# A change to a kernel

A Trainium2 kernel in raw Bass. Each change is traced through the code before it is run; then its result is given, and at the end why.

## The inputs

From the reference program:

~~~python
kernel_name = 'mk_decoder_postln_d4_seqx_r8_01f4f5'
~~~

The reference program's inputs, by name, type and shape:

~~~text
x: float32 [16, 128, 128]
ctx_1024: float32 [16, 128, 128]
mask_BxS2_bk1: bool [16, 128]
mask_BxS2_bk0: bool [16, 128]
L0_attn_Wq: float32 [128, 1024]
L0_attn_bq: float32 [1024]
L0_attn_Wkv: float32 [128, 256]
L0_attn_bkv: float32 [256]
L0_attn_Wo: float32 [1024, 128]
L0_xattn_Wq: float32 [128, 128]
L0_xattn_bq: float32 [128]
L0_xattn_Wk: float32 [128, 128]
L0_xattn_bk: float32 [128]
L0_xattn_Wv: float32 [128, 128]
L0_xattn_bv: float32 [128]
L0_xattn_Wo: float32 [128, 128]
L0_xattn_bo: float32 [128]
L0_ffn_router_w: float32 [8, 128]
L0_ffn_gate_w: float32 [8, 128, 256]
L0_ffn_gate_b: float32 [8, 256]
L0_ffn_up_w: float32 [8, 128, 256]
L0_ffn_up_b: float32 [8, 256]
L0_ffn_down_w: float32 [8, 256, 128]
L0_ffn_down_b: float32 [8, 128]
L1_attn_qkv_w: float32 [128, 384]
L1_attn_qkv_b: float32 [384]
L1_attn_proj_w: float32 [128, 128]
L1_attn_proj_b: float32 [128]
L1_attn_rel_bias: float32 [127, 16]
L1_xattn_Wq: float32 [128, 128]
L1_xattn_bq: float32 [128]
L1_xattn_Wk: float32 [128, 128]
L1_xattn_bk: float32 [128]
L1_xattn_Wv: float32 [128, 128]
L1_xattn_bv: float32 [128]
L1_xattn_Wo: float32 [128, 128]
L1_xattn_bo: float32 [128]
L1_ffn_We: float32 [8, 128, 128]
L1_ffn_be: float32 [8, 128]
L1_ffn_Wg: float32 [128, 8]
L1_ffn_bg: float32 [8]
L2_attn_W_Q: float32 [128, 128]
L2_attn_W_K: float32 [128, 128]
L2_attn_W_V: float32 [128, 128]
L2_attn_W_O: float32 [128, 128]
L2_xattn_Wq: float32 [128, 1024]
L2_xattn_Wkv: float32 [128, 2048]
L2_xattn_Wo: float32 [1024, 128]
L2_xattn_bo: float32 [128]
L2_ffn_w_gate: float32 [384, 128]
L2_ffn_w_up: float32 [384, 128]
L2_ffn_w_down: float32 [128, 384]
L3_attn_Wq: float32 [128, 128]
L3_attn_Wk: float32 [128, 128]
L3_attn_Wv: float32 [128, 128]
L3_attn_Wo: float32 [128, 128]
L3_xattn_g1: float32 [128]
L3_xattn_b1: float32 [128]
L3_xattn_g2: float32 [128]
L3_xattn_b2: float32 [128]
L3_xattn_Wq: float32 [128, 1024]
L3_xattn_Wkv: float32 [128, 2048]
L3_xattn_Wout: float32 [1024, 128]
L3_ffn_ln_gamma: float32 [128]
L3_ffn_ln_beta: float32 [128]
L3_ffn_fc1_q: int32 [128, 512]
L3_ffn_fc1_scales: float32 [1, 512]
L3_ffn_fc1_bias: float32 [512]
L3_ffn_fc2_q: int32 [512, 128]
L3_ffn_fc2_scales: float32 [4, 128]
L3_ffn_fc2_bias: float32 [128]
~~~

## The kernel

This version passes the check below. Parts that the changes do not touch are left out, as marked.

~~~python
from contextlib import ExitStack
import numpy as np
import concourse.bass as bass
from concourse import mybir
F32 = mybir.dt.float32
BF16 = mybir.dt.bfloat16
I32 = mybir.dt.int32
U8 = mybir.dt.uint8
ALU = mybir.AluOpType
ACT = mybir.ActivationFunctionType
AX = mybir.AxisListType
B, S, D = 16, 128, 128
G = 4
NIT = B // G
P = 128
EPS = 1e-5
NEG = -1e30
MAGIC = 1.5 * 2.0 ** 23
NE = 8
WINDOW = 64
EARLY = {
# ... lines 22 to 29 stand in the diff
    "ffn": [],
}
UNITS = {"mqa": 2, "h8": 4, "h8r": 4, "moe": 8, "lin": 2, "h64c": 4, "h64m": 8, "ffn": 2}
SOFTMAX = ("mqa", "h8", "h8r", "h64m", "h64c")
STAGES = {
    "scores": tuple(UNITS),
    "negmax": ("mqa", "h8", "h8r", "h64m"),
# ... lines 37 to 39 left out
    "silu": ("moe", "ffn"),
    "gate": ("moe",),
    "second": SOFTMAX + ("moe", "ffn"),
    "pt_act": ("h64m",),
    "pt_dve": ("mqa", "h8", "h8r", "h64c"),
    "acc": ("moe", "lin", "ffn"),
    "values": SOFTMAX,
}
class Layer:
    def __init__(self, name, kind, mask=None, ctx=False, bias=False, out_bias=False):
        self.name, self.kind, self.mask, self.ctx, self.bias, self.out_bias = name, kind, mask, ctx, bias, out_bias
LOOP_A = [
    Layer("L0_attn", "mqa", mask="causal"),
    Layer("L0_xattn", "h8", mask="causal", ctx=True, bias=True, out_bias=True),
    Layer("L0_ffn", "moe"),
    Layer("L1_attn", "h8", mask="relpos", bias=True, out_bias=True),
    Layer("L1_xattn", "h8", ctx=True, bias=True, out_bias=True),
    Layer("L1_ffn", "lin"),
    Layer("L2_attn", "h8r", mask="causal"),
    Layer("L2_xattn", "h64c", ctx=True, out_bias=True),
]
LOOP_C = [
    Layer("L3_attn", "h8r", mask="causal"),
# ... lines 63 to 65 left out
class Plan:
    def __init__(self, layers):
        self.layers = layers
        self.steps = [(L, b) for L in range(len(layers)) for b in range(G)]
        self.units, self.first, self.last = [], [], []
        for s, (L, b) in enumerate(self.steps):
            self.first.append(len(self.units))
            self.units += [(s, i) for i in range(UNITS[layers[L].kind])]
            self.last.append(len(self.units) - 1)
        self.n = len(self.units)
# ... lines 76 to 82 stand in the diff
        for n in self.slots():
            self.uses += self.early.get(n, [])
            for part, s in self.after.get(n, []):
                if part == 0 and self.kind(s) in SOFTMAX:
                    self.uses.append((s, "y", "dve"))
                if part == self.turn_part(s):
                    self.uses.append((s, "xT", "act"))
        self.at = {(s, name): u for u, (s, name, _) in enumerate(self.uses)}
# ... lines 91 to 94 left out
    def kind(self, s):
        return self.layer(s).kind
# ... lines 97 to 101 left out
    def turn_part(self, s):
        return None if self.next_kind(s) is None else 2 if self.affine_next(s) else 1
# ... lines 104 to 107 left out
        return sum(self.kind(s) in STAGES[stage] for s, _ in self.units[:n + 1])
# ... lines 109 to 112 left out
def over(ap, n):
    return ap.unsqueeze(1).to_broadcast([ap.shape[0], n, ap.shape[1]])
def along(ap, n):
    return ap.unsqueeze(2).to_broadcast([ap.shape[0], ap.shape[1], n])
def quantised_ffn(nc, sb, sem, scope, w, w_in, dram, cols, state, state_t, ident, neg_half, banks, q_in, fc1_q, fc2_q):
# ... lines 118 to 145 left out
    with nc.Block() as block:
        @block.sync
        def _(sp):
            sp.dma_start(wq[:, :, :].rearrange("p c d -> p (c d)"), dram["L2_ffn"]).then_inc(w_in["L2_ffn"], 16)
            for layer in LOOP_C:
                sp.dma_start(w[layer.name][:, :], dram[layer.name]).then_inc(w_in[layer.name], 16)
            sp.dma_start(fc1_q[:, :], dram["fc1_q"]).then_inc(q_in, 16)
            sp.dma_start(fc2_q[:, :], dram["fc2_q"]).then_inc(q_in, 16)
        @block.vector
        def _(dve):
            done = [0]
            def link(op):
                done[0] += 1
                op.then_inc(chain_dve, 1)
                dve.wait_ge(chain_dve, done[0])
# ... lines 161 to 180 left out
            dve.tensor_tensor(rounded, rounded, along(bscale[:, :], 32), ALU.mult).then_inc(wq_ready, 1)
# ... lines 182 to 213 left out
            for g in range(4):
# ... lines 215 to 217 left out
                dve.tensor_tensor(R[:, sl, :], heads_view(banks[u % 8][:, :], 4), state[:, sl, :], ALU.add).then_inc(down_taken, 1)
# ... lines 219 to 225 left out
                dve.tensor_scalar(ve[:, sl], mv[:, sl, 1], EPS, None, ALU.add).then_inc(var_ready, 1)
# ... lines 227 to 232 left out
        def _(pool):
            for k in range(3):
                pool.wait_ge(max_part, k + 1)
                pool.partition_all_reduce(gmax[:, k:k + 1], pmax[:, k:k + 1], P, bass.bass_isa.ReduceOp.max).then_inc(max_all, 1)
            pool.wait_ge(scale_ready, UP + 1)
            for c in range(FC):
                up = hid[:, FC + c, :]
                pool.tensor_scalar(up, up, inv[:, UP:UP + 1], MAGIC, ALU.mult, ALU.add).then_inc(up_chain, 1)
                pool.wait_ge(up_chain, c + 1)
                pool.tensor_scalar(up, up, -MAGIC, scl[:, UP:UP + 1], ALU.add, ALU.mult).then_inc(up_ready, 1)
            for k in range(3, 5):
                pool.wait_ge(max_part, k + 1)
                pool.partition_all_reduce(gmax[:, k:k + 1], pmax[:, k:k + 1], P, bass.bass_isa.ReduceOp.max).then_inc(max_all, 1)
            for g in range(4):
                pool.wait_ge(var_ready, g + 1)
                pool.tensor_tensor(rstd[:, 4 * g:4 * g + 4], ve[:, 4 * g:4 * g + 4], neg_half[:, :], ALU.pow).then_inc(rstd_ready, 1)
        @block.tensor
        def _(pe):
            pe.wait_ge(wq_ready, 1)
            for u in range(N_W):
                for j in range(3):
                    mm = pe.transpose(banks[u][:, j * P:(j + 1) * P], wr[:, 3 * u + j, :], ident)
                mm.then_inc(bank_full, 1)
            pe.wait_ge(xq_ready, 1)
            for t in range(N_X):
                for j in range(4):
                    mm = pe.transpose(banks[N_W + t][:, j * P:(j + 1) * P], xq[:, 4 * t + j, :], ident)
                mm.then_inc(bank_full, 1)
            pe.wait_ge(bank_taken, N_W + N_X)
            for k in range(N_H):
                u = N_W + N_X + k
                if u >= N_W + N_X + 1:
                    pe.wait_ge(bank_taken, max(u - 7, N_W + N_X))
                pe.matmul(banks[u % 8][:, :], wt[:, k // 4, :], xqt[:, (k % 4) * 512:(k % 4 + 1) * 512], start=True, stop=True).then_inc(bank_full, 1)
            pe.wait_ge(prod_ready, FC)
            pe.wait_ge(bank_taken, N_W + N_X + N_H)
            for g in range(4):
                u = N_W + N_X + N_H + g
                for j in range(4):
                    t = 4 * g + j
                    for c in range(FC):
                        mm = pe.matmul(banks[u % 8][:, j * D:(j + 1) * D], hid[:, c, t * S:(t + 1) * S], wt[:, 6 + c, :], start=c == 0, stop=c == FC - 1)
                mm.then_inc(bank_full, 1)
            for g in range(4):
                u = N_W + N_X + N_H + 4 + g
                pe.wait_ge(x_ready, g + 1)
                for j in range(4):
                    mm = pe.transpose(banks[u % 8][:, j * S:(j + 1) * S], state[:, 4 * g + j, :], ident)
                mm.then_inc(bank_full, 1)
        @block.scalar
        def _(act):
            for u in range(N_W):
                act.wait_ge(bank_full, u + 1)
                act.activation(wt[:, 3 * u:3 * u + 3, :], heads_view(banks[u][:, 0:3 * P], 3), ACT.Copy).then_inc(bank_taken, 1)
            for t in range(N_X):
                act.wait_ge(bank_full, N_W + t + 1)
                act.activation(xqt[:, t * 512:(t + 1) * 512], banks[N_W + t][:, :], ACT.Copy).then_inc(bank_taken, 1)
            for k in range(N_H):
                u = N_W + N_X + k
                act.wait_ge(bank_full, u + 1)
                act.activation(hid[:, k // 4, (k % 4) * 512:(k % 4 + 1) * 512], banks[u % 8][:, :], ACT.Copy).then_inc(bank_taken, 1)
            for c in range(FC):
                act.wait_ge(gate_ready, c + 1)
                act.activation(sig[:, c, :], hid[:, c, :], ACT.Sigmoid).then_inc(sig_ready, 1)
            for g in range(4):
                u = N_W + N_X + N_H + 4 + g
                act.wait_ge(bank_full, u + 1)
                act.activation(state_t[:, 4 * g:4 * g + 4, :], heads_view(banks[u % 8][:, :], 4), ACT.Copy).then_inc(bank_taken, 1)
def decoder_kernel(nc, dram, out, cols):
    ctx = ExitStack()
    with ctx:
        def sb(name, shape, dt=F32, scope=ctx):
            return scope.enter_context(nc.sbuf_tensor(name, shape, dt))
        def sem(name):
            return ctx.enter_context(nc.semaphore(name))
        def part(tensor, pack, name):
            a, n = cols[pack][name]
            return tensor[:, a:a + n]
        w_in = {k: sem(f"w_in_{k}") for k in cols}
        body_names = ["x_in", "xt_in", "ctx_in", "mask_in", "x_out",
                      "proj_ready",
                      "proj_by_act", "proj_by_dve",
                      "masked",
                      "rope_ready",
# ... lines 317 to 324 left out
        sems = {n: sem("body_" + n) for n in body_names}
# ... lines 326 to 328 left out
        score_bank = [ctx.enter_context(nc.psum_tensor(f"score_bank{i}", [P, 512], F32)) for i in range(3)]
        second_bank = [ctx.enter_context(nc.psum_tensor(f"second_bank{i}", [P, 512], F32)) for i in range(2)]
        value_bank = ctx.enter_context(nc.psum_tensor("value_bank", [P, 512], F32))
        proj_bank = [ctx.enter_context(nc.psum_tensor(f"proj_bank{i}", [P, 512], F32)) for i in range(2)]
# ... lines 333 to 339 stand in the diff
        causal_b = sb("causal_b", [P, 4, P], BF16)
        neg_half = sb("neg_half", [P, G])
        state = sb("state", [P, B, D])
        def run_loop(tag, plan, w, scope, last_loop, state_t=None):
            X = sb(tag + "x", [P, G, D], scope=scope)
# ... lines 345 to 352 left out
            PT = sb(tag + "probs_t", [P, 2, 512], scope=scope)
# ... lines 354 to 357 left out
            QK = sb(tag + "qk", [P, 2, 2, S], scope=scope)
            RT2 = sb(tag + "rt", [P, 2, 2, S], scope=scope)
            Qg = sb(tag + "qg", [P, 2, 4, S], scope=scope)
            Km = sb(tag + "km", [P, 2, 4, S], scope=scope)
            Vm = sb(tag + "vm", [P, 2, 4, D], scope=scope)
# ... lines 363 to 378 left out
            else:
# ... lines 380 to 383 left out
                mask_u8 = sb(tag + "mask_u8", [P, G, S], U8, scope=scope)
                clip_hi = sb(tag + "clip_hi", [P, G, S], scope=scope)
                lg = sb(tag + "lg", [P, G, NE], scope=scope)
# ... lines 387 to 395 stand in the diff
                winv = sb(tag + "winv", [P, G], scope=scope)
# ... lines 397 to 402 stand in the diff
                    pool.memset(Qz[64:128, :, :, 0, :], 0.0)
            iters = nc.Fori(0, NIT)
            it = iters.__enter__()
            names = [plan.layers[L].name for L, _ in plan.steps]
            def used(eng, s, name):
# ... lines 408 to 410 left out
            def after_reader(eng, s, name):
                eng.wait_ge(*used(eng, s, name))
            def state_t_ready(eng, s):
                if s < G:
                    if last_loop:
                        eng.wait_ge(sems["state_in_act"], 1)
                    else:
                        eng.wait_ge(sems["xt_in"], 16)
                else:
                    after_reader(eng, s - G, "xT")
            def state_ready(eng, s):
                if s < G:
                    if last_loop:
                        eng.wait_ge(sems["state_in_dve"], 1)
                    else:
                        eng.wait_ge(sems["x_in"], 16)
                else:
                    eng.wait_ge(sems["x_ready"], s - G + 1)
            def weights(eng, s):
                eng.wait_ge(w_in[names[s]], 16)
            def W(s, name):
                return part(w[names[s]], names[s], name)
            def out_before(n):
                k = 1 if last_loop else 0
                for m in range(min(n, plan.n)):
                    s, i, kind, _ = plan.unit(m)
# ... lines 437 to 440 left out
            with nc.Block() as block:
                @block.sync
                def _(sp):
                    if last_loop:
                        sp.dma_start(CX[:, :, :].rearrange("p a n -> p (a n)"), dram["ctx"][bass.ds(it, 1)].rearrange("a p n -> p (a n)")).then_inc(sems["ctx_in"], 16)
                        sp.dma_start(mask_u8[:, :, :].rearrange("p a n -> p (a n)"), dram["mask_bk0"][bass.ds(it, 1)].rearrange("a n -> (a n)").partition_broadcast(P)).then_inc(sems["mask_in"], 16)
                        for b in range(G):
                            sp.wait_ge(sems["x_ready"], (len(plan.layers) - 1) * G + b + 1)
                            sp.dma_start(out[bass.ds(it * G + b, 1)].rearrange("a p d -> p (a d)"), X[:, b, :]).then_inc(sems["x_out"], 16)
                        sp.wait_ge(sems["x_out"], 16 * G)
                    else:
                        sp.dma_start(XT[:, :, :].rearrange("p a n -> p (a n)"), dram["xT"][bass.ds(it, 1)].rearrange("a p n -> p (a n)")).then_inc(sems["xt_in"], 16)
                        sp.dma_start(X[:, :, :].rearrange("p a n -> p (a n)"), dram["x"][bass.ds(it, 1)].rearrange("a p n -> p (a n)")).then_inc(sems["x_in"], 16)
                        sp.dma_start(CT[:, :, :].rearrange("p a n -> p (a n)"), dram["ctxT"][bass.ds(it, 1)].rearrange("a p n -> p (a n)")).then_inc(sems["ctx_in"], 16)
                        sp.dma_start(mask_u8[:, :, :].rearrange("p a n -> p (a n)"), dram["mask_bk1"][bass.ds(it, 1)].rearrange("a n -> (a n)").partition_broadcast(P)).then_inc(sems["mask_in"], 16)
                @block.tensor
                def _(pe):
# ... lines 458 to 462 left out
                    def project(s, name):
# ... lines 464 to 491 left out
                        elif kind == "h64c":
# ... lines 493 to 500 left out
                            if name[0] == "v":
                                mm = pe.matmul(bank[:, :], CT[:, b, :], W(s, "Wv")[:, half * 512:(half + 1) * 512], start=True, stop=True)
                        else:
                            after_reader(pe, s - G, "xT")
                            i = int(name[1])
                            if name[0] == "q":
                                for j in range(4):
                                    c = 4 * i + j
                                    mm = pe.matmul(bank[:, j * S:(j + 1) * S], W(s, "Wq")[:, c * P:(c + 1) * P], KV[:, b, 1, :], start=True, stop=True)
                            elif name[0] == "k":
                                for j in range(2):
                                    c = 2 * i + j
                                    mm = pe.matmul(bank[:, j * 256:(j + 1) * 256], W(s, "Wk")[:, c * P:(c + 1) * P],
                                                   KV[:, b, :, :].rearrange("p a k -> p (a k)"), start=True, stop=True)
                            else:
                                mm = pe.matmul(bank[:, :], KV[:, b, i // 2, :], W(s, "Wv")[:, (i % 2) * 512:(i % 2 + 1) * 512], start=True, stop=True)
                        mm.then_inc(sems["proj_ready"], 1)
                    def scores(n):
                        s, i, kind, b = plan.unit(n)
                        bank = score_bank[n % 3]
                        if n >= 3:
                            k3 = plan.unit(n - 3)[2]
                            done = {"moe": ("gate_done", "gate"), "lin": ("acc_done", "acc"), "ffn": ("silu_done", "silu"),
                                    "h64c": ("clip_done", "clip")}.get(k3, ("exp_done", "exp"))
                            pe.wait_ge(sems[done[0]], plan.count(done[1], n - 3))
                        if i == 0:
# ... lines 527 to 533 stand in the diff
                                if b == 0:
                                    weights(pe, s)
                                state_t_ready(pe, s)
                        mask = plan.layer(s).mask
                        if mask == "causal":
# ... lines 539 to 541 left out
                        elif mask == "relpos":
                            pe.matmul(bank[:, :], ident, W(s, "relpos")[:, i * 512:(i + 1) * 512], start=True, stop=False)
# ... lines 544 to 546 left out
                        elif kind in ("h8", "h8r"):
                            mm = pe.matmul(bank[:, :], Qg[:, s % 2, i, :], Km[:, s % 2, :, :].rearrange("p j k -> p (j k)"), start=mask is None, stop=True)
# ... lines 549 to 554 left out
                        elif kind == "moe":
                            for j in range(4):
                                c = (2 * i + j % 2) * P
                                mm = pe.matmul(bank[:, j * S:(j + 1) * S], W(s, "gate_w" if j < 2 else "up_w")[:, c:c + P], XT[:, b, :], start=True, stop=True)
# ... lines 559 to 565 left out
                    def second(n):
# ... lines 567 to 576 left out
                        if kind in SOFTMAX:
                            pe.wait_ge(sems["norm_done"], plan.count("norm", n))
                            for j in range(4):
                                mm = pe.transpose(bank[:, j * S:(j + 1) * S], Pb[:, n % 3, j * S:(j + 1) * S], ident)
                        elif kind == "moe":
                            pe.wait_ge(sems["gate_done"], plan.count("gate", n))
                            for j in range(2):
                                c = (2 * i + j) * D
                                mm = pe.matmul(bank[:, 0:D], H[:, n % 3, j, :], W(s, "down_w")[:, c:c + D], start=j == 0, stop=j == 1)
# ... lines 586 to 590 left out
                    def values(n):
# ... lines 592 to 597 left out
                        if outs:
                            pe.wait_ge(sems["out_taken"], outs)
                        pt = PT[:, n % 2, :]
                        if kind == "mqa":
# ... lines 602 to 608 stand in the diff
                                mm = pe.matmul(value_bank[64 * (j % 2):64 * (j % 2) + 64, (j // 2) * S:(j // 2 + 1) * S],
                                               V64[:, s % 2, 0, h * 64:(h + 1) * 64], pt[:, j * S:(j + 1) * S], start=True, stop=True)
                        else:
                            for c in range(2):
                                for j in range(2):
                                    h = 2 * i + j
                                    mm = pe.matmul(value_bank[64 * j:64 * j + 64, 0:S], V64[:, s % 2, c, h * 64:(h + 1) * 64],
                                                   pt[:, (2 * j + c) * S:(2 * j + c + 1) * S], start=c == 0, stop=c == 1)
                        mm.then_inc(sems["values_ready"], 1)
                    def output(s):
                        bank = open_use(s, "y")
                        pe.wait_ge(sems["out_taken"], out_before(plan.last[s] + 1))
                        chunks = 1 if plan.kind(s) in ("h8", "h8r") else 8
                        for c in range(chunks):
                            mm = pe.matmul(bank[:, 0:D], OT[:, s % 2, c, :], W(s, "Wo")[:, c * D:(c + 1) * D], start=c == 0, stop=c == chunks - 1)
                        mm.then_inc(sems["proj_ready"], 1)
                    def turn(s):
                        b = plan.steps[s][1]
                        bank = open_use(s, "xT")
                        if plan.affine_next(s):
                            pe.wait_ge(sems["norm2_ready"], 1 + sum(plan.affine_next(t) for t in range(s)))
                            mm = pe.transpose(bank[:, 0:S], LH[:, b, :], ident)
                        else:
                            pe.wait_ge(sems["x_ready"], s + 1)
                            mm = pe.transpose(bank[:, 0:S], X[:, b, :], ident)
                        mm.then_inc(sems["proj_ready"], 1)
                    if last_loop:
                        pe.wait_ge(sems["ctx_norm"], 1)
                        for b in range(G):
                            mm = pe.transpose(value_bank[:, b * S:(b + 1) * S], CX[:, b, :], ident)
                        mm.then_inc(sems["values_ready"], 1)
                    for n in plan.slots():
                        for s, name, _ in plan.early.get(n, []):
# ... lines 642 to 648 left out
                        for p, s in plan.after.get(n, []):
                            if p == 0 and plan.kind(s) in SOFTMAX:
                                output(s)
                            if p == plan.turn_part(s):
                                turn(s)
                @block.scalar
                def _(act):
                    def take(s, name):
                        kind, b = plan.kind(s), plan.steps[s][1]
                        u = plan.at[s, name]
                        bank = proj_bank[u % 2]
                        act.wait_ge(sems["proj_ready"], u + 1)
                        if name == "qk":
# ... lines 662 to 668 stand in the diff
                                op = act.activation(Qz[64 * j:64 * j + 64, s % 2, 4 * half:4 * half + 4, j, :],
                                                    heads_view(bank[64 * j:64 * j + 64, :], 4), ACT.Copy, scale=0.125)
                        elif name[0] == "v":
                            i = int(name[1])
                            op = act.activation(V64[:, s % 2, i // 2, (i % 2) * 512:(i % 2 + 1) * 512], bank[:, :], ACT.Copy)
                        else:
                            to = plan.next_kind(s)
                            if to == "h64m":
                                if b == 0:
                                    act.wait_ge(w_in["L3_xattn"], 16)
                                g, e = (part(w["L3_xattn"], "L3_xattn", k) for k in ("g2", "b2"))
                                op = act.activation(KV[:, b, 1, :], bank[:, 0:S], ACT.Identity, scale=g, bias=e)
                            elif to == "ffn":
                                if b == 0:
                                    act.wait_ge(w_in["L3_ffn"], 16)
                                g, e = (part(w["L3_ffn"], "L3_ffn", k) for k in ("gamma", "beta"))
                                op = act.activation(XT[:, b, :], bank[:, 0:S], ACT.Identity, scale=g, bias=e)
# ... lines 686 to 688 left out
                    def front(n):
                        s, i, kind, b = plan.unit(n)
                        if kind in SOFTMAX:
# ... lines 692 to 696 left out
                            for j in range(heads):
# ... lines 698 to 700 left out
                                else:
                                    op = act.activation(p, score_bank[n % 3][:, j * width:(j + 1) * width], ACT.Exp,
                                                        bias=negmax[:, n % 4, j:j + 1], accum_out=rsum[:, n % 4, j:j + 1])
                            op.then_inc(sems["exp_done"], 1)
                        elif kind == "moe":
# ... lines 706 to 708 left out
                            for j in range(2):
                                op = act.activation(HS[:, n % 3, j, :], score_bank[n % 3][:, j * S:(j + 1) * S], ACT.Silu,
                                                    bias=W(s, "gate_b")[:, 2 * i + j:2 * i + j + 1])
                            op.then_inc(sems["silu_done"], 1)
                        elif kind == "ffn":
                            act.wait_ge(sems["scores_ready"], n + 1)
                            for j in range(2):
                                op = act.activation(H[:, n % 3, j, :], score_bank[n % 3][:, j * S:(j + 1) * S], ACT.Silu,
                                                    bias=W(s, "fc1_b")[:, 2 * i + j:2 * i + j + 1])
# ... lines 718 to 742 left out
                    def route(s):
# ... lines 744 to 746 left out
                        act.activation(lexp[:, b, :], lg[:, b, :], ACT.Exp, bias=lmax[:, b:b + 1], accum_out=lsum[:, b:b + 1]).then_inc(sems["route_exp"], 1)
                    if last_loop:
# ... lines 749 to 751 left out
                        act.activation(KV[:, :, 0, :], heads_view(value_bank[:, :], G), ACT.Identity,
                                       scale=part(w["L3_xattn"], "L3_xattn", "g1"), bias=part(w["L3_xattn"], "L3_xattn", "b1")).then_inc(sems["out_taken"], 1)
# ... lines 754 to 769 left out
                def _(dve):
                    chain = [0]
                    def link(op):
                        chain[0] += 1
                        op.then_inc(sems["chain_dve"], 1)
                        dve.wait_ge(sems["chain_dve"], chain[0])
                    def take(s, name):
# ... lines 777 to 783 left out
                        elif kind == "mqa":
                            dve.scalar_tensor_tensor(K8[:, s % 3, :], bank[:, 0:S], D ** -0.5, kpe[:, :], ALU.mult, ALU.add)
                            op = dve.tensor_copy(V8[:, s % 3, :], bank[:, S:2 * S])
                        elif name == "qk":
                            if b == 0:
                                weights(dve, s)
                            dve.tensor_tensor(QK[:, s % 2, :, :], heads_view(bank[:, 0:2 * S], 2), over(W(s, "cos"), 2), ALU.mult)
                            op = dve.tensor_tensor(RT2[:, s % 2, :, :], heads_view(bank[:, 2 * S:4 * S], 2), over(W(s, "sin"), 2), ALU.mult)
                        elif name == "v":
                            op = dve.tensor_tensor(Vm[:, s % 2, :, :], over(bank[:, 0:D], 4), value_pick, ALU.mult)
                        elif name == "router":
                            if b == 0:
                                weights(dve, s)
                            if kind == "lin":
                                op = dve.tensor_tensor(lg[:, b, :], bank[:, 0:NE], W(s, "bg"), ALU.add)
                            else:
                                op = dve.tensor_copy(lg[:, b, :], bank[:, 0:NE])
# ... lines 801 to 803 left out
                            op = dve.tensor_copy(K64[:, s % 2, n * i:n * i + n, :], heads_view(bank[:, :], n))
                        elif name[0] == "v":
                            i = int(name[1])
                            op = dve.tensor_copy(V64[:, s % 2, i // 2, (i % 2) * 512:(i % 2 + 1) * 512], bank[:, :])
# ... lines 808 to 814 stand in the diff
                            choose(s)
                    def choose(s):
# ... lines 817 to 834 stand in the diff
                        s, i, kind, b = plan.unit(n)
                        bank = score_bank[n % 3]
                        if kind in STAGES["negmax"]:
                            heads = 2 if kind == "h64m" else 4
                            dve.wait_ge(sems["scores_ready"], n + 1)
                            dve.tensor_reduce(negmax[:, n % 4, 0:heads], heads_view(bank[:, :], heads), axis=AX.X, op=ALU.max, negate=True).then_inc(sems["negmax_ready"], 1)
                        elif kind == "h64c":
# ... lines 842 to 844 left out
                            dve.scalar_tensor_tensor(heads_view(Pb[:, n % 3, :], 4), heads_view(bank[:, :], 4), -5.0, over(clip_hi[:, b, :], 4),
                                                     ALU.max, ALU.min).then_inc(sems["clip_done"], 1)
                        elif kind == "moe":
                            dve.wait_ge(sems["silu_done"], plan.count("silu", n))
                            for j in range(2):
                                op = dve.scalar_tensor_tensor(H[:, n % 3, j, :], bank[:, (2 + j) * S:(3 + j) * S], W(s, "up_b")[:, 2 * i + j:2 * i + j + 1],
                                                              HS[:, n % 3, j, :], ALU.add, ALU.mult)
                            op.then_inc(sems["gate_done"], 1)
                    def inverse(n):
                        s, i, kind, b = plan.unit(n)
                        if kind in SOFTMAX:
                            heads = 2 if kind == "h64m" else 4
                            dve.wait_ge(sems["exp_done"], plan.count("exp", n))
                            dve.reciprocal(rinv[:, n % 4, 0:heads], rsum[:, n % 4, 0:heads]).then_inc(sems["rsum_ready"], 1)
                    def back(n):
# ... lines 860 to 864 left out
                        elif kind in STAGES["acc"]:
                            k = plan.count("acc", n)
                            if i == 0:
                                dve.wait_ge(sems["acc_start"], 1 + sum(plan.kind(t) in STAGES["acc"] for t in range(s)))
# ... lines 869 to 883 left out
                    def add_and_stats(s):
                        b, kind = plan.steps[s][1], plan.kind(s)
                        if kind in SOFTMAX:
                            u = plan.at[s, "y"]
                            if plan.layer(s).out_bias:
                                dve.wait_ge(sems["resid_ready"], 1 + sum(plan.layer(t).out_bias for t in range(s)))
# ... lines 890 to 892 left out
                            dve.tensor_tensor(R[:, b, :], proj_bank[u % 2][:, 0:D], (XR if plan.layer(s).out_bias else X)[:, b, :], ALU.add).then_inc(sems["proj_by_dve"], 1)
                            after_reader(dve, s, "y")
                        else:
                            dve.wait_ge(sems["acc_done"], plan.count("acc", plan.last[s]))
                        link(dve.bn_stats(st6[:, b, :], R[:, b, :]))
                        link(dve.bn_aggr(mv[:, b, :], st6[:, b, :]))
                        dve.tensor_scalar(ve[:, b:b + 1], mv[:, b, 1:2], EPS, None, ALU.add).then_inc(sems["var_ready"], 1)
                    def normalise(s):
# ... lines 901 to 905 left out
                        dve.tensor_scalar(to, R[:, b, :], mv[:, b, 0:1], rstd[:, b:b + 1], ALU.subtract, ALU.mult).then_inc(sems["x_ready"], 1)
                        if plan.affine_next(s):
# ... lines 908 to 910 left out
                            dve.tensor_scalar(ve2[:, b:b + 1], mv2[:, b, 1:2], EPS, None, ALU.add).then_inc(sems["stat2_ready"], 1)
                    def normalise_again(s):
                        b = plan.steps[s][1]
                        dve.wait_ge(sems["rstd2_ready"], 1 + sum(plan.affine_next(t) for t in range(s)))
                        dve.tensor_scalar(LH[:, b, :], X[:, b, :], mv2[:, b, 0:1], rstd2[:, b:b + 1], ALU.subtract, ALU.mult).then_inc(sems["norm2_ready"], 1)
                    if last_loop:
                        dve.tensor_copy(X[:, :, :], state[:, bass.ds(it * G, G), :]).then_inc(sems["state_in_dve"], 1)
# ... lines 918 to 924 left out
                        dve.tensor_scalar(ve2[:, :], mv2[:, :, 1], EPS, None, ALU.add).then_inc(sems["ctx_stats"], 1)
# ... lines 926 to 934 left out
                    else:
                        dve.wait_ge(sems["mask_in"], 16)
                        dve.tensor_scalar(clip_hi[:, :, :], mask_u8[:, :, :], 10.0, -5.0, ALU.mult, ALU.add).then_inc(sems["keymask_ready"], 1)
# ... lines 938 to 954 left out
                @block.gpsimd
                def _(pool):
                    chain = [0]
                    def link(op):
                        chain[0] += 1
                        op.then_inc(sems["chain_pool"], 1)
                        pool.wait_ge(sems["chain_pool"], chain[0])
                    def spread(s):
                        if plan.kind(s) == "h8r":
                            pool.wait_ge(sems["rope_ready"], 1 + sum(plan.kind(t) == "h8r" for t in range(s)))
# ... lines 965 to 971 stand in the diff
                            weights(pool, s)
                        state_ready(pool, s)
                        pool.tensor_tensor(XR[:, b, :], X[:, b, :], W(s, "bo"), ALU.add).then_inc(sems["resid_ready"], 1)
                    def start_sum(s):
# ... lines 976 to 979 left out
                        if kind == "ffn":
                            link(pool.tensor_tensor(R[:, b, :], X[:, b, :], half_b2[:, :], ALU.add))
                            pool.tensor_tensor(R[:, b, :], R[:, b, :], X[:, b, :], ALU.add).then_inc(sems["acc_start"], 1)
                            return
                        pool.wait_ge(sems["route_ready"], 1 + sum(plan.kind(t) in ("moe", "lin") for t in range(s)))
                        sums = sum(plan.kind(t) in STAGES["acc"] for t in range(s))
                        if sums:
                            pool.wait_ge(sems["acc_start"], sums)
                        link(pool.tensor_tensor(eb[:, :, :], heads_view(W(s, "be"), NE), along(gatew[:, b, :], D), ALU.mult))
                        link(pool.tensor_tensor(eb[:, 0:4, :], eb[:, 0:4, :], eb[:, 4:8, :], ALU.add))
                        link(pool.tensor_tensor(eb[:, 0:2, :], eb[:, 0:2, :], eb[:, 2:4, :], ALU.add))
                        link(pool.tensor_tensor(eb[:, 0, :], eb[:, 0, :], eb[:, 1, :], ALU.add))
                        pool.tensor_tensor(R[:, b, :], X[:, b, :], eb[:, 0, :], ALU.add).then_inc(sems["acc_start"], 1)
                    def probabilities(n):
                        s, i, kind, b = plan.unit(n)
                        if kind in SOFTMAX:
# ... lines 996 to 998 left out
                            pool.tensor_tensor(p, p, along(rinv[:, n % 4, 0:heads], 512 // heads), ALU.mult).then_inc(sems["norm_done"], 1)
# ... lines 1000 to 1002 left out
                    for n in plan.slots():
# ... lines 1004 to 1016 left out
                        for p, s in plan.after.get(n, []):
# ... lines 1018 to 1021 left out
                            if p == 1 and plan.affine_next(s):
                                pool.wait_ge(sems["stat2_ready"], 1 + sum(plan.affine_next(t) for t in range(s)))
# ... lines 1024 to 1027 left out
        with ExitStack() as scope:
# ... lines 1029 to 1033 left out
            with nc.Block() as block:
                @block.sync
                def _(sp):
                    sp.dma_start(const[:, :], dram["const"]).then_inc(w_in["const"], 16)
                    for layer in LOOP_A:
                        sp.dma_start(w[layer.name][:, :], dram[layer.name]).then_inc(w_in[layer.name], 16)
                @block.vector
                def _(dve):
                    dve.wait_ge(w_in["const"], 16)
                    dve.tensor_copy(ident_b[:, :], ident)
                    dve.tensor_copy(causal_b[:, :, :], over(part(const, "const", "causal"), 4))
                @block.gpsimd
                def _(pool):
                    pool.memset(neg_half[:, :], -0.5)
                    pool.wait_ge(w_in["const"], 16)
                    pool.wait_ge(w_in["L0_attn"], 16)
                    pe_t = part(const, "const", "pe")
                    pool.tensor_tensor(qpe[:, :, :], over(pe_t, 8), along(part(w["L0_attn"], "L0_attn", "bq"), S), ALU.add)
                    pool.tensor_scalar(kpe[:, :], pe_t, part(w["L0_attn"], "L0_attn", "bkv")[:, 0:1], D ** -0.5, ALU.add, ALU.mult)
            run_loop("a_", Plan(LOOP_A), w, scope, False)
        with ExitStack() as scope:
# ... lines 1055 to 1064 left out
            with ExitStack() as own:
                quantised_ffn(nc, sb, sem, own, w, w_in, dram, cols, state, state_t, ident, neg_half,
                              score_bank + second_bank + [value_bank] + proj_bank, q_in, fc1_q, fc2_q)
            with nc.Block() as block:
                @block.vector
                def _(dve):
                    dve.wait_ge(w_in["L3_ffn"], 16)
                    dve.wait_ge(q_in, 32)
                    ffn = w["L3_ffn"]
                    dve.scalar_tensor_tensor(fc1[:, :], fc1_q[:, :], -128.0, part(ffn, "L3_ffn", "fc1_s"), ALU.add, ALU.mult)
                    dve.scalar_tensor_tensor(fc2[:, :, :].rearrange("p c d -> p (c d)"), fc2_q[:, :], -128.0, part(ffn, "L3_ffn", "fc2_s"), ALU.add, ALU.mult)
                    dve.tensor_scalar(half_b2[:, :], part(ffn, "L3_ffn", "fc2_b"), 0.5, None, ALU.mult)
            run_loop("c_", Plan(LOOP_C), w, scope, True, state_t)
def rope_tables():
    f = np.float32
    pos = np.arange(S, dtype=f)
    freq2 = (f(1.0) / f(10000.0) ** (np.arange(0, 8, 2, dtype=f) / f(8))).astype(f)
    freq3 = (f(10000.0) ** (-np.arange(0, 8, 2, dtype=f) / f(8))).astype(f)
    a2 = (freq2[np.arange(8) % 4][:, None] * pos[None, :]).astype(f)
    a3 = (freq3[np.arange(8) // 2][:, None] * pos[None, :]).astype(f)
    sign2 = np.where(np.arange(8) < 4, -1, 1).astype(f)[:, None]
    sign3 = np.where(np.arange(8) % 2 == 0, -1, 1).astype(f)[:, None]
    rows = lambda a: np.tile(a.astype(f), (16, 1))
    return rows(np.cos(a2)), rows(np.sin(a2) * sign2), rows(np.cos(a3)), rows(np.sin(a3) * sign3)
# ... lines 1089 to 1096 stand in the diff
    pos = np.arange(S, dtype=f)[:, None]
# ... lines 1098 to 1104 stand in the diff
    def row(v):
        return np.broadcast_to(v.reshape(1, -1), (P, v.size))
    def chunks(m):
        return m.reshape(-1, P, m.shape[1]).transpose(1, 0, 2).reshape(P, -1)
    def padded(m, n):
        return np.concatenate([m, np.zeros((P, n - m.shape[1]), m.dtype)], axis=1)
    cos2, sin2, cos3, sin3 = rope_tables()
    d = np.arange(P)
    turn2, turn3 = d // 8 * 8 + (d % 8 + 4) % 8, d ^ 1
    rel = np.arange(WINDOW)[:, None] - np.arange(WINDOW)[None, :] + WINDOW - 1
    relpos = np.full((S, 16, S), NEG, np.float32)
    for k in range(0, S, WINDOW):
        relpos[k:k + WINDOW, :, k:k + WINDOW] = i["L1_attn_rel_bias"][rel].transpose(0, 2, 1)
    packs = {"const": constants()}
    packs["L0_attn"] = [("Wq", i["L0_attn_Wq"]), ("Wkv", i["L0_attn_Wkv"]), ("Wo", chunks(i["L0_attn_Wo"])),
                        ("bq", column(i["L0_attn_bq"])), ("bkv", column(i["L0_attn_bkv"]))]
    for n in ("L0_xattn", "L1_xattn"):
        packs[n] = [(k, i[f"{n}_{k}"]) for k in ("Wq", "Wk", "Wv", "Wo")] + [(k, column(i[f"{n}_{k}"])) for k in ("bq", "bk", "bv")] + [("bo", row(i[f"{n}_bo"]))]
    packs["L0_ffn"] = [("Wr", padded(i["L0_ffn_router_w"].T, 64)),
                       ("gate_w", i["L0_ffn_gate_w"].transpose(1, 0, 2).reshape(P, -1)), ("up_w", i["L0_ffn_up_w"].transpose(1, 0, 2).reshape(P, -1)),
                       ("down_w", chunks(i["L0_ffn_down_w"].reshape(-1, D))),
                       ("gate_b", column(i["L0_ffn_gate_b"].reshape(-1))), ("up_b", column(i["L0_ffn_up_b"].reshape(-1))), ("be", row(i["L0_ffn_down_b"]))]
# ... lines 1127 to 1133 stand in the diff
        packs[n] = [("Wq", wq), ("Wk", wk), ("Wv", wv), ("Wo", wo), ("Wq_turned", wq[:, turned]), ("Wk_turned", wk[:, turned]), ("cos", c), ("sin", s)]
    packs["L2_xattn"] = [("Wq", i["L2_xattn_Wq"]), ("Wk", i["L2_xattn_Wkv"][:, :1024]), ("Wv", i["L2_xattn_Wkv"][:, 1024:]), ("Wo", chunks(i["L2_xattn_Wo"])),
                         ("bo", row(i["L2_xattn_bo"]))]
    packs["L2_ffn"] = [("gate", chunks(i["L2_ffn_w_gate"])), ("up", chunks(i["L2_ffn_w_up"])), ("down", i["L2_ffn_w_down"])]
# ... lines 1138 to 1142 left out
def kernel(**inputs):
    import concourse.bacc as bacc
    from concourse.bass_utils import run_bass_kernel_spmd
    i = {k: np.asarray(v) for k, v in inputs.items()}
    packs = laid_out(i)
    arrays, cols = {}, {}
    for name, parts in packs.items():
# ... lines 1150 to 1153 left out
        arrays[name] = np.ascontiguousarray(np.concatenate([a for _, a in parts], axis=1))
    tokens = lambda a: np.ascontiguousarray(a.reshape(NIT, G, S, D).transpose(0, 2, 1, 3).reshape(NIT, P, G * D))
    widths = lambda a: np.ascontiguousarray(a.reshape(NIT, G, S, D).transpose(0, 3, 1, 2).reshape(NIT, P, G * S))
# ... lines 1157 to 1171 left out
~~~

## The check

Each version is built for the chip and then run in the instruction-level simulator with its race detector on. The run must end, and the outputs must be finite and agree with the reference within bounds. A version can fail by a data race, a semaphore race, a deadlock, NaN or inf, wrong values, a read of memory that it has not written, or a refusal by the build. The simulator fills memory that was never written with NaN and refuses most reads of bytes that still belong to an earlier tile. The race detector takes semaphore waits and drains, with what follows from them, as order. Queue order serves between TensorE's matmuls and transposes, except in the row-tile case below; on another engine it does not order a compute instruction's write after an earlier compute instruction's read, whatever the distance. It also counts as data races, when nothing orders them, two engines on one PSUM bank and 32-partition quadrant, reads included; two matmuls from different row tiles of one tiling mode into one bank and quadrant; and two Pool instructions in which different Q7 cores both read or both write the same 16 partitions, the cores being counted from each operand's start partition. A wait on an engine's compute instruction covers its earlier compute instructions. Most reads of SBUF or PSUM bytes last written under another tensor's name are refused, padding included.

## Change 1, to the kernel above

~~~diff
--- before.py
+++ after.py
@@ -22,8 +22,8 @@
     "mqa": [("q0", 3, "dve"), ("q1", 3, "dve"), ("kv", 3, "dve")],
     "h8": [("qk", 3, "act"), ("v", 3, "dve")],
     "h8r": [("qk", 3, "dve"), ("v", 3, "dve")],
-    "moe": [("router", 3, "dve")],
-    "lin": [("router", 3, "dve")],
+    "moe": [("router", 24, "dve")],
+    "lin": [("router", 24, "dve")],
     "h64c": [("q0", 5, "act"), ("q1", 5, "act"), ("k0", 4, "dve"), ("k1", 4, "dve"), ("v0", 3, "act"), ("v1", 3, "dve")],
     "h64m": [("q0", 7, "act"), ("q1", 7, "act"), ("k0", 6, "dve"), ("k1", 6, "dve"), ("k2", 5, "dve"), ("k3", 5, "dve"),
              ("v0", 4, "act"), ("v1", 4, "dve"), ("v2", 3, "act"), ("v3", 3, "dve")],
@@ -76,7 +76,8 @@
         self.early, self.after = {}, {}
         for s in range(len(self.steps)):
             for name, ahead, eng in EARLY[self.kind(s)]:
-                self.early.setdefault(max(self.first[s] - ahead, -3), []).append((s, name, eng))
+                made = self.last[s - G] + 3 + self.turn_part(s - G) if s >= G else -3
+                self.early.setdefault(max(self.first[s] - ahead, made), []).append((s, name, eng))
             for part in range(3):
                 self.after.setdefault(self.last[s] + 2 + part, []).append((part, s))
         self.uses = []
@@ -333,7 +334,6 @@
         const = sb("const", [P, sum(n for _, n in cols["const"].values())])
         ident = part(const, "const", "ident")
         head_scale = part(const, "const", "group")
-        head_pick = part(const, "const", "pick")
         value_pick = part(const, "const", "vpick").rearrange("p (j d) -> p j d", j=4)
         lower = part(const, "const", "lower").rearrange("p (i j) -> p i j", i=NE)
         ident_b = sb("ident_b", [P, P], BF16)
@@ -387,9 +387,7 @@
                 lmax = sb(tag + "lmax", [P, G], scope=scope)
                 lexp = sb(tag + "lexp", [P, G, NE], scope=scope)
                 lsum = sb(tag + "lsum", [P, G], scope=scope)
-                linv = sb(tag + "linv", [P, G], scope=scope)
-                beat = sb(tag + "beat", [P, G, NE, NE], scope=scope)
-                tie = sb(tag + "tie", [P, G, NE, NE], scope=scope)
+                beat = sb(tag + "beat", [P, G, NE, 2, NE], scope=scope)
                 rank = sb(tag + "rank", [P, G, NE], scope=scope)
                 pick = sb(tag + "pick", [P, G, NE], scope=scope)
                 wsum = sb(tag + "wsum", [P, G], scope=scope)
@@ -397,6 +395,9 @@
                 gatew = sb(tag + "gatew", [P, G, NE], scope=scope)
                 eb = sb(tag + "eb", [P, NE, D], scope=scope)
             with nc.Block() as block:
+                @block.vector
+                def _(dve):
+                    dve.memset(Km[:, :, :, :], 0.0)
                 @block.gpsimd
                 def _(pool):
                     pool.memset(Qz[0:64, :, :, 1, :], 0.0)
@@ -527,7 +528,7 @@
                             for name, _, _ in EARLY[kind]:
                                 after_reader(pe, s, name)
                             if kind in ("h8", "h8r"):
-                                pe.wait_ge(sems["masked"], 2 * (1 + sum(plan.kind(t) in ("h8", "h8r") for t in range(s))))
+                                pe.wait_ge(sems["masked"], (1 + sum(plan.kind(t) in ("h8", "h8r") for t in range(s))))
                             if kind == "h64m" and b == 0:
                                 pe.wait_ge(sems["keymask_ready"], 1)
                             if kind == "ffn":
@@ -602,7 +603,7 @@
                             mm = pe.matmul(value_bank[:, :], V8[:, s % 3, :], pt, start=True, stop=True)
                         elif kind in ("h8", "h8r"):
                             for j in range(4):
-                                mm = pe.matmul(value_bank[32 * i:32 * i + 32, 0:S], Vm[:, s % 2, j, 32 * i:32 * i + 32], pt[:, j * S:(j + 1) * S], start=j == 0, stop=j == 3)
+                                mm = pe.matmul(value_bank[32 * j:32 * j + 32, 0:S], Vm[:, s % 2, i, 32 * j:32 * j + 32], pt[:, j * S:(j + 1) * S], start=i == 0, stop=i == 3)
                         elif kind == "h64c":
                             for j in range(4):
                                 h = 4 * i + j
@@ -662,7 +663,9 @@
                             if b == 0:
                                 weights(act, s)
                             act.activation(QK[:, s % 2, 0, :], bank[:, 0:S], ACT.Identity, bias=W(s, "bq"))
-                            op = act.activation(QK[:, s % 2, 1, :], bank[:, S:2 * S], ACT.Identity, bias=W(s, "bk"))
+                            for j in range(4):
+                                rows = slice(32 * j, 32 * j + 32)
+                                op = act.activation(Km[rows, s % 2, j, :], bank[rows, S:2 * S], ACT.Identity, bias=W(s, "bk")[rows, :])
                         elif name[0] == "q":
                             half = int(name[1])
                             for j in range(2):
@@ -808,7 +811,10 @@
                         op.then_inc(sems["proj_by_dve"], 1)
                         if name == "qk":
                             after_reader(dve, s, name)
-                            dve.tensor_tensor(QK[:, s % 2, :, :], QK[:, s % 2, :, :], RT2[:, s % 2, :, :], ALU.add).then_inc(sems["rope_ready"], 1)
+                            for j in range(4):
+                                rows = slice(32 * j, 32 * j + 32)
+                                dve.tensor_tensor(Km[rows, s % 2, j, :], QK[rows, s % 2, 1, :], RT2[rows, s % 2, 1, :], ALU.add)
+                            dve.tensor_tensor(QK[:, s % 2, 0, :], QK[:, s % 2, 0, :], RT2[:, s % 2, 0, :], ALU.add).then_inc(sems["rope_ready"], 1)
                         if name == "router":
                             after_reader(dve, s, name)
                             dve.tensor_reduce(lmax[:, b:b + 1], lg[:, b, :], axis=AX.X, op=ALU.max, negate=True).then_inc(sems["logits_ready"], 1)
@@ -817,18 +823,15 @@
                         b, kind = plan.steps[s][1], plan.kind(s)
                         k = 1 + sum(plan.kind(t) in ("moe", "lin") for t in range(s))
                         mine, other = along(lg[:, b, :], NE), over(lg[:, b, :], NE)
-                        dve.tensor_tensor(beat[:, b, :, :], other, mine, ALU.is_gt)
-                        link(dve.tensor_tensor(tie[:, b, :, :], other, mine, ALU.is_equal))
-                        link(dve.tensor_tensor(tie[:, b, :, :], tie[:, b, :, :], lower, ALU.mult))
-                        link(dve.tensor_tensor(beat[:, b, :, :], beat[:, b, :, :], tie[:, b, :, :], ALU.add))
-                        link(dve.tensor_reduce(rank[:, b, :], beat[:, b, :, :], axis=AX.X, op=ALU.add))
-                        link(dve.tensor_scalar(pick[:, b, :], rank[:, b, :], 2.0, None, ALU.is_lt))
+                        dve.tensor_tensor(beat[:, b, :, 0, :], other, mine, ALU.is_gt)
+                        link(dve.tensor_tensor(beat[:, b, :, 1, :], other, mine, ALU.is_equal))
+                        link(dve.tensor_tensor(beat[:, b, :, 1, :], beat[:, b, :, 1, :], lower, ALU.mult))
+                        link(dve.tensor_reduce(rank[:, b, :], beat[:, b, :, :, :].rearrange("p i a j -> p i (a j)"), axis=AX.X, op=ALU.add))
                         dve.wait_ge(sems["route_exp"], k)
-                        link(dve.reciprocal(linv[:, b:b + 1], lsum[:, b:b + 1]))
-                        link(dve.scalar_tensor_tensor(pick[:, b, :], lexp[:, b, :], linv[:, b:b + 1], pick[:, b, :], ALU.mult, ALU.mult))
+                        link(dve.scalar_tensor_tensor(pick[:, b, :], rank[:, b, :], 2.0, lexp[:, b, :], ALU.is_lt, ALU.mult))
                         link(dve.tensor_reduce(wsum[:, b:b + 1], pick[:, b, :], axis=AX.X, op=ALU.add))
                         if kind == "moe":
-                            link(dve.tensor_scalar(wsum[:, b:b + 1], wsum[:, b:b + 1], 1e-9, None, ALU.add))
+                            link(dve.scalar_tensor_tensor(wsum[:, b:b + 1], lsum[:, b:b + 1], 1e-9, wsum[:, b:b + 1], ALU.mult, ALU.add))
                         link(dve.reciprocal(winv[:, b:b + 1], wsum[:, b:b + 1]))
                         dve.tensor_scalar(gatew[:, b, :], pick[:, b, :], winv[:, b:b + 1], None, ALU.mult).then_inc(sems["route_ready"], 1)
                     def front(n):
@@ -965,7 +968,6 @@
                         else:
                             after_reader(pool, s, "qk")
                         pool.tensor_tensor(Qg[:, s % 2, :, :], over(QK[:, s % 2, 0, :], 4), along(head_scale, S), ALU.mult).then_inc(sems["masked"], 1)
-                        pool.tensor_tensor(Km[:, s % 2, :, :], over(QK[:, s % 2, 1, :], 4), along(head_pick, S), ALU.mult).then_inc(sems["masked"], 1)
                     def residual(s):
                         b = plan.steps[s][1]
                         if b == 0:
@@ -1089,8 +1091,8 @@
 def constants():
     f = np.float32
     p = np.arange(P)
-    group = np.where(p[:, None] // 32 == np.arange(4)[None, :], f(1.0 / np.sqrt(f(8.0))), 0).astype(f)
     pick = (p[:, None] % 32 // 8 == np.arange(4)[None, :]).astype(f)
+    group = np.where(pick > 0, f(1.0 / np.sqrt(f(8.0))), f(0))
     vpick = np.broadcast_to(pick.T.reshape(1, 4 * P), (P, 4 * P))
     lower = np.broadcast_to(np.tril(np.ones((NE, NE), f), -1).reshape(1, NE * NE), (P, NE * NE))
     causal = np.where(np.tril(np.ones((S, S), bool)), 0, NEG).astype(f)
@@ -1098,7 +1100,7 @@
     ang = pos * np.exp(f(-np.log(10000.0)) * np.arange(0, D, 2, dtype=f) / f(D))[None, :]
     pe = np.zeros((S, D), f)
     pe[:, 0::2], pe[:, 1::2] = np.sin(ang), np.cos(ang)
-    return [("ident", np.eye(P, dtype=f)), ("group", group), ("pick", pick), ("vpick", vpick), ("lower", lower), ("causal", causal), ("pe", pe.T)]
+    return [("ident", np.eye(P, dtype=f)), ("group", group), ("vpick", vpick), ("lower", lower), ("causal", causal), ("pe", pe.T)]
 def laid_out(i):
     def column(v):
         return v.reshape(-1, P).T
@@ -1127,7 +1129,7 @@
     qkv, qkv_b = i["L1_attn_qkv_w"], i["L1_attn_qkv_b"]
     packs["L1_attn"] = [("Wq", qkv[:, 0:D]), ("Wk", qkv[:, D:2 * D]), ("Wv", qkv[:, 2 * D:]), ("Wo", i["L1_attn_proj_w"]),
                         ("bq", column(qkv_b[0:D])), ("bk", column(qkv_b[D:2 * D])), ("bv", column(qkv_b[2 * D:])), ("bo", row(i["L1_attn_proj_b"])),
-                        ("relpos", relpos.reshape(P, -1))]
+                        ("relpos", relpos.reshape(P, 4, 4, S).transpose(0, 2, 1, 3).reshape(P, -1))]
     packs["L1_ffn"] = [("Wr", padded(i["L1_ffn_Wg"], 64)), ("We", i["L1_ffn_We"].transpose(1, 0, 2).reshape(P, -1)), ("be", row(i["L1_ffn_be"])), ("bg", row(i["L1_ffn_bg"]))]
     for n, turned, q, c, s in (("L2_attn", turn2, "W_", cos2, sin2), ("L3_attn", turn3, "W", cos3, sin3)):
         wq, wk, wv, wo = (i[f"{n}_{q}{k}"].T for k in (("Q", "K", "V", "O") if q == "W_" else ("q", "k", "v", "o")))
~~~

### Trace

1. The hunks, in order.
- EARLY: router lead 3 to 24 for "moe" and "lin"; touches `plan.early`, `uses`, `proj_bank[u % 2]`.
- Plan: early slot clamped by `made`, for every kind.
- `head_pick` removed.
- `linv` and `tie` removed; `beat` becomes [P, G, NE, 2, NE].
- New `dve.memset(Km, 0.0)` in the block before the loop.
- PE wait on `masked` halved.
- h8 value matmuls: `value_bank[32*j:32*j+32, 0:S]`, `Vm[:, s%2, i, 32*j:...]`, flags on `i`.
- ACT `take("qk")` writes the diagonal blocks of `Km`.
- DVE rope writes the diagonal blocks of `Km`.
- `choose` fused; touches `beat`, `rank`, `pick`, `wsum`.
- Pool's `Km` write and its `masked` increment removed.
- `group` becomes a p%32//8 pick; `pick` leaves the pack.
- `relpos` head axes swapped.

2. Head mapping. Old: `Qg[i]` keeps rows 32i..32i+31 and `Km[j]` keeps rows with p%32//8 == j, so unit i, block j is head 4i+j. New: `Qg[i]` keeps p%32//8 == i and `Km[j]` keeps rows 32j..32j+31. The product keeps rows 32j+8i..32j+8i+7, head 4j+i. For `relpos`, head h = 4a+c; after the transpose the index [c, a] puts head 4j+i at unit i, block j. This agrees with the scores.

3. Value matmuls by hand. `Vm[:, s%2, i, 32j:32j+32]` is V columns 32j..32j+31, zeroed except 32j+8i..+7, the dims of head 4j+i. Unit 0: four matmuls, quadrants 0 to 3, each with `start=True`. The Trainium skill, "PSUM — Partial Sum Buffer", states that a first matmul clears bits only in the bank on the quadrants it writes, so the four groups leave each other alone. Units 1 to 3 accumulate; unit 3 has stop. All four use rows 0..127 of the array, so they are column tiles, not row tiles. Output partition 96 is a listed tile position in the Trainium skill, "TensorE: Matmul & The Clock Gate". After unit 3 every row of `value_bank[:, 0:S]` holds its head's values.

4. Who empties `value_bank`? Old: unit i finished quadrant i. New: no quadrant is complete before unit 3. A per-unit evacuation of quadrant i would now copy partial sums. The evacuation and the body of `out_before` are left out (437 to 440, 718 to 742), and the diff does not touch them. The printed `output` has `chunks = 1` for h8 and waits `out_taken` at `plan.last[s] + 1`. The point stays undecided on printed lines and carries no verdict.

5. Slots. LOOP_A first units: mqa steps 0 to 3 at 0, 2, 4, 6; h8 steps 4 to 7 at 8, 12, 16, 20; moe steps 8 to 11 at 24, 32, 40, 48, last 55; step 12 at 56. With turn_part 1, `made = last[s-4] + 4`.
- Step 4: max(5, 1+4) = 5, unchanged. Step 5: max(9, 7) = 9.
- Step 8: max(0, 11+4) = 15; step 9: 19; step 10: 23; step 11: max(24, 27) = 27.
- `turn(4)` sits in slot last+2+1 = 14. Slot 15's early uses come after it in PE program order, so the router's wait on "xT" of step 4 can be met.
- lin steps 20 to 23 start at 88, 90, 92, 94, with last[16] = 75: slots 79, 83, 87, 91, all before their first units.
- Step 24 (first 96, last[20] = 89): max(93, 93) = 93.
- Step 28 (h64c, first 112, last[24] = 99): 107 against 103, unchanged.
The `uses` list is rebuilt from the same tables, so bank parity and counts follow. Routers keep step order, so `route_exp` and `route_ready` counts hold.

6. Early router buffers. `lg`, `lexp`, `gatew` and `beat` are indexed by b. Step 20+b overwrites what step 8+b used. Step 20's router needs xT of step 16, which follows step 12, which follows `x_ready` of step 8, which follows its accumulation and `acc_start`. The readers of `gatew` are thereby behind it. How `route(s)` is placed on ACT is left out.

7. `masked` count. One increment per h8 step remains, the `Qg` write; the wait is 1 + earlier h8 steps. Step 4 waits 1, step 5 waits 2. Matched.

8. `Km` read after write. For "h8", ACT's last `op` (j = 3) carries the take's increment, and `scores` calls `after_reader(pe, s, name)` for "qk"; a wait covers earlier ACT instructions. For "h8r", the four `Km` adds precede the add that increments `rope_ready`; Pool waits on it and increments `masked`; PE waits on `masked`. The adds read `QK` and `RT2` after `after_reader(dve, s, name)`. Both inputs start at partition 32j, the same quadrant, and ACT's bias is sliced to the same rows. The memset writes all of `Km` under its name, in an earlier block than the loop.

9. `Km` write after read: does the new writer overtake PE's reads two steps back? Step 6 is projected in slot 13 and writes `Km[:, 0]`; step 4 read it in units 8 to 11, step 5 uses parity 1. ACT waits `proj_ready` at u+1, incremented by the slot-13 projection matmul; that wait covers PE's earlier instructions, including `scores(11)` if issued by slot 12. With leads of 3 and the clamp at -3 in LOOP_C, step 2 is at slot 5 and step 0's last scores is unit 3. The PE slot loop (642 to 648) is left out; a scores lag above one slot would be needed to break this, while `after` already starts at last+2. The DVE take for h8r has its first wait left out, and it reads the same projection bank before the adds. A change of writer engine (ACT step 15, DVE step 25 on parity 1) is separated by the residual chain.

10. Removed Pool instruction. Its increment covered itself and Pool's earlier compute instructions, which the remaining `Qg` increment also covers. `QK[:, ., 1]` now has no Pool reader; for "h8" nobody writes or reads it. `QK[:, ., 0]` of step s+2 is rewritten after a projection that follows `scores` of step s, which waited `masked`. Closed by that wait.

11. `choose`. The first two writes go to disjoint halves of `beat`; the linked second covers the first. The reduce over (a j) is 16 contiguous elements and equals wins plus ties. `pick = (rank < 2) * lexp`, after the link on `rank` and the `route_exp` wait. Old weight: (e/L)/(W/L + 1e-9) = e/(W + 1e-9·L), which is the new `lsum*1e-9 + wsum`. `lsum` is covered by the `route_exp` wait. The top logit gives exp(0) = 1, so `wsum` ≥ 1 and the reciprocal is finite. `beat` takes 2048 bytes, as `beat` plus `tie` did.

12. Weighing. No printed line yields a fault: mapping, counts and slots agree. The riskiest new access is ACT's and DVE's direct write of `Km`, closed by `act.wait_ge(sems["proj_ready"], u + 1)` on one side and by the `after_reader` and `masked` waits on the other. Open points are the unseen evacuation of `value_bank` and the unseen placement of `route` under the earlier slots (race). The forecast is a pass, with moderate confidence.

Verdict before the run: it passes the check (chance of passing: 66 in 100).

### Result

The version passed the check.

## Why change 1 passed

A near version failed with a data race:

~~~text
RaceCondition: Serialization hazard (Pool instruction with Q7 core 4 writing SBUF partitions 64-79 then Pool instruction with Q7 core 0 writing SBUF partitions 64-79): the earlier instruction is Pool instruction #9 and engine Pool is only synchronized with Pool instructions through #8 when the current instruction issues; two Q7 cores both reading, or both writing, the same 16 SBUF partitions at the same time can corrupt data and hang the Pool engine (seen on trn2 hardware). Make the Pool engine wait for the earlier instruction's completion before it issues the current one.
Earlier instruction:
I-90 :  PL Memset out=[dt.float32@a_km_set:[[1024, 128], [1, 1024]]] mode=Const constant=0 
[cut]
~~~

From that version to this one:

~~~diff
--- before.py
+++ after.py
@@ -396,7 +396,9 @@
                 eb = sb(tag + "eb", [P, NE, D], scope=scope)
             with nc.Block() as block:
+                @block.vector
+                def _(dve):
+                    dve.memset(Km[:, :, :, :], 0.0)
                 @block.gpsimd
                 def _(pool):
-                    pool.memset(Km[:, :, :, :], 0.0)
                     pool.memset(Qz[0:64, :, :, 1, :], 0.0)
                     pool.memset(Qz[64:128, :, :, 0, :], 0.0)
~~~

The place closest to breaking is the new zero fill of `Km`, and the line that keeps it right is `dve.memset(Km[:, :, :, :], 0.0)` under `@block.vector`.

The near version had `pool.memset(Km[:, :, :, :], 0.0)` ahead of the two `Qz` memsets, with no wait between them. The message names it as the earlier instruction: I-90 on `a_km_set`, 128 partitions of 1024 elements. It starts at partition 0, so core 4 writes partitions 64-79. The later instruction is cut from the message. It is likely `pool.memset(Qz[64:128, :, :, 0, :], 0.0)`, which starts at partition 64, so core 0 writes 64-79.

The rule comes from the message: two different Q7 cores must not both write the same 16 partitions unordered, and here the tensors even differ. The Trainium skill, "GPSIMD Engine Reference", says that consecutive Pool instructions are no barrier between the cores. The hazard is real on trn2.

Both `Qz` memsets also stand in the passing version. They cover partitions 0-63 and 64-127, so they share none. With the `Km` fill on VectorE, no full-height Pool write is left in that block. The diagonal `Km` writes reach TensorE through `after_reader(pe, s, name)` and the `masked` wait.

The trace in hindsight. Steps 2, 3, 7 and 8 carried the pass. Step 8 never asked why the memset's engine matters beside the Pool memsets, which is where the near version broke.

Step 9 is false in "ACT step 15, DVE step 25 on parity 1". `L1_xattn` is also "h8" (steps 16 to 19), so the last ACT writer there is step 19. "Separated by the residual chain" is false too: step 19 has b = 3 and step 25 has b = 1. Step 25's projection, slot 97, follows step 19's scores, units 84 to 87, on TensorE.

Steps 4, 5, 6 and 9 rested on left-out lines. The simulator pass settles the `value_bank` evacuation and `route` doubts for this check.

To carry over. When a change adds a memset or other setup write, work out for its engine which neighbours it gets: on Pool, count the cores from each operand's start partition and look for unordered instructions that put different cores on the same 16 partitions, whatever the tensors.
